# A change to a kernel

A Trainium2 kernel in Tile for eight cores. Each change is traced through the code before it is run; then its result is given, and at the end why.

## The reference

~~~python
import numpy as np
import jax
import jax.numpy as jnp
def _softmax(x, axis=-1):
    return jax.nn.softmax(x, axis=axis)
def _gelu(x):
    return jax.nn.gelu(x, approximate=True)
def _silu(x):
    return jax.nn.silu(x)
def _sigmoid(x):
    return jax.nn.sigmoid(x)
def _layernorm(x, axis=-1, eps=1e-05):
    m = jnp.mean(x, axis=axis, keepdims=True)
    v = jnp.var(x, axis=axis, keepdims=True)
    return (x - m) / jnp.sqrt(v + eps)
def _scatter_add(tgt, idx, src, axis=0):
    return tgt.at[idx].add(src)
def _segment_sum(src, seg, n):
    return jax.ops.segment_sum(src, seg, n)
kernel_name = 'mk_seq_postln_d1_jaxref_r8_d7400a'
def setup_float32(seed: int=0):
    np.random.seed(seed)
    _w = jnp.asarray
    def _L0_attn_setup():
        import jax, jax.numpy as jnp
        import numpy as np
        B, N, D, H = (8, 128, 128, 16)
        HD = D // H
        SCALE = HD ** (-0.5)
        key = jax.random.key(0)
        k1, k2, k3, k4, k5 = jax.random.split(key, 5)
        return {'x': jax.random.normal(k1, (B, N, D), dtype=jnp.float32), 'qkv_w': jax.random.normal(k2, (3 * D, D), dtype=jnp.float32) * 0.02, 'qkv_b': jax.random.normal(k3, (3 * D,), dtype=jnp.float32) * 0.02, 'fc_w': jax.random.normal(k4, (D, D), dtype=jnp.float32) * 0.02, 'fc_b': jax.random.normal(k5, (D,), dtype=jnp.float32) * 0.02}
    _L0_attn_in = _L0_attn_setup()
    def _L0_ffn_setup():
        import jax, jax.numpy as jnp
        import numpy as np
        D_IN, D_HID = (128, 512)
        def _ternary(key, shape):
            return jax.random.randint(key, shape, -1, 2).astype(jnp.float32)
        def _tlin(x, w, s):
            return jnp.einsum('bsi,oi->bso', x, w) * s
        key = jax.random.key(0)
        ks = jax.random.split(key, 12)
        inv = lambda fan: 1.0 / np.sqrt(fan).astype(np.float32)
        return {'x': jax.random.normal(ks[0], (4, 256, D_IN), dtype=jnp.float32), 'w1_w': _ternary(ks[1], (D_HID, D_IN)), 'w1_s': jax.random.uniform(ks[2], (D_HID,), dtype=jnp.float32) * inv(D_IN), 'w2_w': _ternary(ks[3], (D_HID, D_IN)), 'w2_s': jax.random.uniform(ks[4], (D_HID,), dtype=jnp.float32) * inv(D_IN), 'h1_w': _ternary(ks[5], (D_HID, D_HID)), 'h1_s': jax.random.uniform(ks[6], (D_HID,), dtype=jnp.float32) * inv(D_HID), 'h2_w': _ternary(ks[7], (D_HID, D_HID)), 'h2_s': jax.random.uniform(ks[8], (D_HID,), dtype=jnp.float32) * inv(D_HID), 'w3_w': _ternary(ks[9], (D_IN, D_HID)), 'w3_s': jax.random.uniform(ks[10], (D_IN,), dtype=jnp.float32) * inv(D_HID)}
    _L0_ffn_in = _L0_ffn_setup()
    _d = {'L0_attn_x': _L0_attn_in['x'], 'L0_attn_qkv_w': _L0_attn_in['qkv_w'], 'L0_attn_qkv_b': _L0_attn_in['qkv_b'], 'L0_attn_fc_w': _L0_attn_in['fc_w'], 'L0_attn_fc_b': _L0_attn_in['fc_b'], 'L0_ffn_w1_w': _L0_ffn_in['w1_w'], 'L0_ffn_w1_s': _L0_ffn_in['w1_s'], 'L0_ffn_w2_w': _L0_ffn_in['w2_w'], 'L0_ffn_w2_s': _L0_ffn_in['w2_s'], 'L0_ffn_h1_w': _L0_ffn_in['h1_w'], 'L0_ffn_h1_s': _L0_ffn_in['h1_s'], 'L0_ffn_h2_w': _L0_ffn_in['h2_w'], 'L0_ffn_h2_s': _L0_ffn_in['h2_s'], 'L0_ffn_w3_w': _L0_ffn_in['w3_w'], 'L0_ffn_w3_s': _L0_ffn_in['w3_s']}
    _x0 = _d['L0_attn_x']
    _d['L0_attn_x'] = jax.random.normal(jax.random.fold_in(jax.random.key(0), 1), (4, 512, 128), dtype=_x0.dtype)
    del _x0
    return _d
def reference_float32(L0_attn_x, L0_attn_qkv_w, L0_attn_qkv_b, L0_attn_fc_w, L0_attn_fc_b, L0_ffn_w1_w, L0_ffn_w1_s, L0_ffn_w2_w, L0_ffn_w2_s, L0_ffn_h1_w, L0_ffn_h1_s, L0_ffn_h2_w, L0_ffn_h2_s, L0_ffn_w3_w, L0_ffn_w3_s):
    def _L0_attn_ref(x, qkv_w, qkv_b, fc_w, fc_b):
        import jax, jax.numpy as jnp
        import numpy as np
        B, N, D, H = (8, 128, 128, 16)
        HD = D // H
        SCALE = HD ** (-0.5)
        b, n, d = x.shape
        qkv = (jnp.einsum('bnd,ed->bne', x, qkv_w) + qkv_b).reshape(b, n, H, 3 * HD)
        q, k, v = jnp.split(qkv, 3, axis=-1)
        q = q.transpose(0, 2, 1, 3)
        k = k.transpose(0, 2, 1, 3)
        v = v.transpose(0, 2, 1, 3)
        attn = jax.nn.softmax(jnp.einsum('bhqd,bhkd->bhqk', q, k) * SCALE, axis=-1)
        out = jnp.einsum('bhqk,bhkd->bhqd', attn, v)
        out = out.transpose(0, 2, 1, 3).reshape(b, n, d)
        return jnp.einsum('bnd,ed->bne', out, fc_w) + fc_b + x
    def _L0_ffn_ref(x, w1_w, w1_s, w2_w, w2_s, h1_w, h1_s, h2_w, h2_s, w3_w, w3_s):
        import jax, jax.numpy as jnp
        import numpy as np
        D_IN, D_HID = (128, 512)
        def _ternary(key, shape):
            return jax.random.randint(key, shape, -1, 2).astype(jnp.float32)
        def _tlin(x, w, s):
            return jnp.einsum('bsi,oi->bso', x, w) * s
        h = jax.nn.silu(_tlin(x, w1_w, w1_s)) * _tlin(x, w2_w, w2_s)
        h = jax.nn.gelu(_tlin(h, h1_w, h1_s), approximate=False)
        h = jax.nn.gelu(_tlin(h, h2_w, h2_s), approximate=False)
        return _tlin(h, w3_w, w3_s)
    x = L0_attn_x
    x = _layernorm(x + _L0_attn_ref(x, L0_attn_qkv_w, L0_attn_qkv_b, L0_attn_fc_w, L0_attn_fc_b), axis=-1)
    x = _layernorm(x + _L0_ffn_ref(x, L0_ffn_w1_w, L0_ffn_w1_s, L0_ffn_w2_w, L0_ffn_w2_s, L0_ffn_h1_w, L0_ffn_h1_s, L0_ffn_h2_w, L0_ffn_h2_s, L0_ffn_w3_w, L0_ffn_w3_s), axis=-1)
    return x
_drawn_inputs = setup_float32
def setup_float32(seed=0):
    import zlib
    import numpy as np
    out = dict(_drawn_inputs(seed))
    spreads = {}
    factors = {'L0_attn_qkv_w': 8.0,
     'L0_attn_qkv_b': 8.0,
     'L0_attn_fc_w': 8.0,
     'L0_attn_fc_b': 5.495,
     'L0_ffn_w1_w': 8.0,
     'L0_ffn_w1_s': 8.0,
     'L0_ffn_w2_w': 8.0,
     'L0_ffn_w2_s': 8.0,
     'L0_ffn_h1_w': 8.0,
     'L0_ffn_h1_s': 8.0,
     'L0_ffn_h2_w': 8.0,
     'L0_ffn_h2_s': 8.0,
     'L0_ffn_w3_w': 8.0,
     'L0_ffn_w3_s': 8.0}
    for name, (base, spread) in spreads.items():
        noise = np.random.default_rng([zlib.crc32(name.encode()), seed]).standard_normal(out[name].shape)
        drawn = base * np.exp(spread * noise) if base else spread * noise
        out[name] = jnp.asarray(drawn.astype(out[name].dtype))
    for name, factor in factors.items():
        out[name] = (out[name] * factor).astype(out[name].dtype)
    return out
def setup_inputs():
    return {k: jnp.asarray(v).astype(jnp.bfloat16) for k, v in setup_float32(0).items()}
def reference(**inputs):
    out = reference_float32(**{k: v.astype(jnp.float32) for k, v in inputs.items()})
    return jax.tree.map(lambda v: v.astype(jnp.bfloat16), out)
~~~

## The kernel

This version passes the check below.

~~~python
import contextlib
import math
import concourse.bass as bass
import concourse.tile as tile
from concourse import mybir
from concourse.libnrt import ArmIdentity
from concourse.kernels.custom_comms.operand import get_peer_info
AF = mybir.ActivationFunctionType
OP = mybir.AluOpType
AX = mybir.AxisListType
ENG = mybir.EngineType
F32 = mybir.dt.float32
BF = mybir.dt.bfloat16
SCALE = 8 ** -0.5
EPS = 1e-5
SHIFT = 70.0 / SCALE
ARMS = 128
GROW = 1.0234375
L_MIN = 1e-34
def input_shard_spec():
    batch = ("core_a", "core_b")
    spec = {"L0_attn_x": (batch, None, None)}
    for n in ("w1", "w2"):
        spec[f"L0_ffn_{n}_w"] = (batch, None)
        spec[f"L0_ffn_{n}_s"] = (batch,)
    for n in ("h1", "h2"):
        spec[f"L0_ffn_{n}_w"] = (batch, "hbm")
        spec[f"L0_ffn_{n}_s"] = (batch,)
    return spec
def _rank_addr(arm, r):
    want = arm.logical - arm.logical % 8 + r
    for k in range(ARMS):
        a = ArmIdentity(k, n=ARMS)
        if a.logical == want and a.pa.rid == arm.pa.rid:
            return a.pa
    raise ValueError(want)
def kernel(tc, ins, outs):
    nc = tc.nc
    out = outs[0]
    with tc.sbuf_pool(name="cst", bufs=1) as cst, tc.sbuf_pool(name="wrk", bufs=2) as wrk, \
            tc.sbuf_pool(name="pp", bufs=1) as pp, \
            tc.psum_pool(name="ps", bufs=2) as ps:
        order = {ENG.PE, ENG.Activation, ENG.DVE, ENG.Pool, ENG.SP}
        k = _Kernel(tc, nc, ins, cst, wrk, ps, pp)
        with contextlib.ExitStack() as spool:
            k.pss = spool.enter_context(tc.psum_pool(name="pss", bufs=2))
            with tc.manual_schedule(engines=order):
                k.start()
                k.front()
            with tc.manual_schedule(engines={ENG.Activation}):
                k.attend()
                spool.close()
                k.clear()
                with tc.collective(replica_groups=[list(range(8))], shared_outs=[k.every[:]], sems=1) as cc, \
                        tc.psum_pool(name="pst", bufs=4, reuse_waits="tile") as k.pst:
                    k.cc = cc
                    k.tail()
        o2 = out[:, :, :].rearrange("b (r p t) e -> p (b r) t e", r=2, p=128)
        nc.sync.dma_start(out=o2[:, 0], in_=k.mine[:])
        nc.sync.dma_start(out=o2[:, 1:8], in_=k.every[:, 1:8])
class _Kernel:
    def __init__(self, tc, nc, ins, cst, wrk, ps, pp):
        self.tc, self.nc, self.ins, self.cst, self.wrk, self.ps, self.pp = tc, nc, ins, cst, wrk, ps, pp
    def c(self, shape, name, dt=BF):
        return self.cst.tile(shape, dt, name=name)
    def ld(self, eng, shape, name, src):
        t = self.c(shape, name)
        eng.dma_start(out=t[:], in_=src)
        return t
    def start(self):
        nc, ins, g, v = self.nc, self.ins, self.nc.gpsimd, self.nc.vector
        self.hb = nc.tensor.partition_id() % 2
        x = ins["L0_attn_x"]
        self.xk = self.ld(nc.sync, [128, 2, 2, 128], "xk", x[0, :, :].rearrange("(h p t) d -> p h t d", h=2, p=128))
        self.wn = self.ld(nc.scalar, [96, 4, 128], "wn", ins["L0_attn_qkv_w"][:, :].rearrange("(c p) d -> p c d", p=96))
        nc.scalar.preload_act_table_set("natural_log_exp_and_others")
        col = lambda n: ins[n].rearrange("(p o) -> p o", p=128)
        self.brow0 = self.ld(nc.sync, [1, 384], "brow0", ins["L0_attn_qkv_b"].rearrange("(o e) -> o e", o=1))
        self.raw = self.c([128, 768], "raw")
        self.sraw = self.c([128, 4], "sraw")
        o = 0
        for i, n in enumerate(("w1", "w2", "h1", "h2")):
            w = ins[f"L0_ffn_{n}_w"]
            nc.sync.dma_start(out=self.raw[:, o:o + w.shape[1]], in_=w[:, :])
            o += w.shape[1]
        for i, n in enumerate(("w1", "w2", "h1", "h2")):
            nc.sync.dma_start(out=self.sraw[:, i:i + 1], in_=col(f"L0_ffn_{n}_s"))
        self.s3 = self.ld(nc.sync, [128, 1], "s3", col("L0_ffn_w3_s"))
        self.n3 = self.ld(nc.sync, [128, 512], "n3", ins["L0_ffn_w3_w"][:, :])
        self.vb = self.c([128, 128], "vb")
        self.fcb = self.c([128, 128], "fcb")
        vb = dict(out=self.vb[:, 0:1], in_=ins["L0_attn_qkv_b"].rearrange("(h s j) -> h j s", s=3, j=8)[:, :, 2])
        self.fcw = self.ld(nc.sync, [128, 128], "fcw", ins["L0_attn_fc_w"][:, :])
        self.zz = self.c([128, 512], "zz")
        v.memset(self.zz[:], 0.0)
        self.wTp = self.c([128, 2, 8, 32], "wTp")
        v.memset(self.wTp[:], 0.0)
        self.bpad = self.c([1, 8, 32], "bpad")
        v.memset(self.bpad[:], 0.0)
        v.memset(self.bpad[:, :, 16:18], -SHIFT)
        self.one1 = self.c([1, 128], "one1")
        v.memset(self.one1[:], 1.0)
        self.every = self.c([128, 8, 2, 128], "every")
        self.mine = self.c([128, 2, 128], "mine")
        self.x1T = self.c([128, 256], "x1T")
        self.r2 = [self.c([128, 2, 256], f"r2{i}") for i in range(2)]
        self.pt3 = [self.c([128, 1024], f"p{i}") for i in range(3)]
        self.ident = ident = self.c([128, 128], "ident")
        g.memset(ident[:], 0.0)
        hm = self.hm = self.c([128, 4, 2], "hm", F32)
        g.memset(hm[:], 1.0)
        spr = self.c([128, 4, 2], "spr", F32)
        g.memset(spr[:], 0.0)
        self.selN = self.c([128, 4, 32], "selN")
        g.memset(self.selN[:], 0.0)
        g.affine_select(out=ident[:], in_=ident[:], compare_op=OP.not_equal, fill=1.0, base=0,
                        pattern=[[-1, 128]], channel_multiplier=1)
        g.affine_select(out=hm[:], in_=hm[:], compare_op=OP.is_ge, fill=0.0, base=0,
                        pattern=[[-32, 4], [-8, 2]], channel_multiplier=1)
        g.affine_select(out=hm[:], in_=hm[:], compare_op=OP.is_ge, fill=0.0, base=7,
                        pattern=[[32, 4], [8, 2]], channel_multiplier=-1)
        g.affine_select(out=spr[:], in_=spr[:], compare_op=OP.not_equal, fill=1.0, base=-16,
                        pattern=[[-32, 4], [-1, 2]], channel_multiplier=1)
        g.tensor_scalar(self.selN[:, :, 16:18], hm[:], GROW, None, op0=OP.mult)
        self.tiny = self.c([128, 1], "tiny", F32)
        g.memset(self.tiny[:], 1e-30)
        self.eps = self.c([128, 1], "eps", F32)
        g.memset(self.eps[:], EPS)
        self.lm = self.c([128, 3], "lm", F32)
        self.lrow = self.c([128, 16, 9], "lrow")
        g.memset(self.lrow[:], 0.0)
        g.memset(self.lrow[0:1, :, 8:9], 1e-37)
        self.row01 = self.c([128, 128], "row01")
        g.memset(self.row01[:], 0.0)
        g.memset(self.row01[0:2], 1.0)
        self.nhalf = self.c([128, 1], "nhalf", F32)
        g.memset(self.nhalf[:], -0.5)
        self.vaug = self.c([128, 4, 16, 9], "vaug")
        g.memset(self.vaug[:, :, :, 8:9], 1.0)
        hs = self.c([128, 8], "hs")
        g.tensor_tensor(hs[:], hm[:].rearrange("p g j -> p (g j)"), spr[:].rearrange("p g j -> p (g j)"), op=OP.add)
        self.mk = self.c([128, 8, 128], "mk")
        g.tensor_copy(self.mk[:], hs[:].unsqueeze(2).to_broadcast([128, 8, 128]))
        self.kneg = self.c([128, 1], "kneg", F32)
        v.tensor_reduce(out=self.kneg[:], in_=spr[:].rearrange("p g j -> p (g j)"), axis=AX.X, op=OP.add, negate=True)
        for z in (self.vb, self.fcb):
            v.memset(z[:], 0.0)
        nc.sync.dma_start(**vb)
        nc.sync.dma_start(out=self.fcb[:, 0:1], in_=col("L0_attn_fc_b"))
    def dummy(self, k, n=256):
        for _ in range(k):
            self.nc.tensor.matmul(self.dm[:, 0:n], lhsT=self.zz[:, 0:128], rhs=self.zz[:, 0:n], start=True, stop=True)
    def front(self):
        nc, ps, wrk, v, a, pe = self.nc, self.ps, self.wrk, self.nc.vector, self.nc.scalar, self.nc.tensor
        ident, wTp, vaug = self.ident, self.wTp, self.vaug
        self.dmk = None
        self.sp, self.pt, self.o, self.ab, self.on, self.y, self.oT, self.x1, self.dg = {}, {}, {}, {}, {}, {}, {}, {}, {}
        self.th, self.u, self.bs, self.g, self.r1, self.h = {}, {}, {}, {}, {}, {}
        self.dm = ps.tile([128, 512], F32, name="dm", tag="o")
        pe.matmul(self.dm[:, 0:256], lhsT=self.zz[:, 0:128], rhs=self.zz[:, bass.ds(self.hb * 256, 256)], start=True, stop=True)
        self.dummy(3)
        xp = ps.tile([128, 512], BF, name="xp", tag="m")
        for i in range(4):
            pe.transpose(xp[:, i * 128:(i + 1) * 128], self.xk[:, i // 2, i % 2, :], ident[:])
        self.xT = xT = self.c([128, 576], "xT")
        v.memset(xT[:, 512:576], 0.0)
        v.tensor_copy(xT[:, 0:512], xp[:])
        a.copy(self.bpad[:, :, 0:16].rearrange("o h (a j) -> o h a j", a=2),
               self.brow0[:].rearrange("o (h a s j) -> o s h a j", a=2, s=3, j=8)[:, 0])
        wp = [ps.tile([128, 192], BF, name="wp0", tag="m"), self.pss.tile([128, 192], BF, name="wp1", tag="s")]
        for i in range(4):
            pe.transpose(wp[i // 2][:, 96 * (i % 2):96 * (i % 2) + 96], self.wn[:, i, :], ident[0:96, 0:96])
        qp0 = ps.tile([128, 258], F32, name="qp0", tag="o")
        for i in range(2):
            pe.matmul(qp0[:, 256 + i:257 + i], lhsT=self.bpad[:, 4 * i:4 * i + 4].rearrange("o g r -> o (g r)"),
                      rhs=self.one1[:, 0:1], start=True, stop=True)
        wpv = [w[:].rearrange("d (h a s j) -> d s h a j", a=2, s=3, j=8) for w in wp]
        wto = lambda q, i: wTp[:, q, 4 * i:4 * i + 4, 0:16].rearrange("d h (a j) -> d h a j", a=2)
        v.tensor_copy(wto(1, 0), wpv[0][:, 1])
        a.copy(wto(0, 0), wpv[0][:, 0])
        v.tensor_copy(wto(1, 1), wpv[1][:, 1])
        v.tensor_copy(wto(0, 1), wpv[1][:, 0])
        bcol = self.bcol = self.c([128, 2], "bcol", F32)
        v.tensor_copy(bcol[:], qp0[:, 256:258])
        wTv = self.c([128, 128], "wTv")
        for i in range(2):
            a.copy(wTv[:, 64 * i:64 * i + 64].rearrange("d (h j) -> d h j", j=8),
                   wp[i][:].rearrange("d (h s j) -> d s h j", s=3, j=8)[:, 2])
        kT = self.kT = [self.c([128, 512], f"kT{i}") for i in range(2)]
        qm = self.qm = [[self.c([128, 2, 4, 128], f"qm{i}{t}") for t in range(2)] for i in range(2)]
        selN = self.selN[:].rearrange("p g r -> p (g r)")
        def projk(i, dst):
            pe.matmul(dst, lhsT=wTp[:, 1, 4 * i:4 * i + 4].rearrange("d g r -> d (g r)"), rhs=xT[:, 0:512], start=True, stop=True)
        def projq(i, dst):
            pe.matmul(dst, lhsT=wTp[:, 0, 4 * i:4 * i + 4].rearrange("d g r -> d (g r)"),
                      rhs=xT[:, bass.ds(self.hb * 256, 256)], start=True, stop=True)
        def qfin(i, t, src, ct):
            xq = wrk.tile([128, 128], BF, name=f"xq{i}{t}", tag="xq")
            if i == 0:
                v.scalar_tensor_tensor(out=xq[:], in0=src, scalar=bcol[:, 0:1], in1=ct, op0=OP.add, op1=OP.add)
            else:
                v.tensor_tensor(xq[:], src, ct, op=OP.add)
            for hq in range(2):
                v.tensor_tensor(qm[i][t][:, hq], xq[:].unsqueeze(1).to_broadcast([128, 4, 128]),
                                self.mk[:, 4 * hq:4 * hq + 4], op=OP.mult)
        qsq = [self.c([128, 256], f"qsq{i}") for i in range(2)]
        ksq = [self.c([128, 512], f"ksq{i}") for i in range(2)]
        k2 = [self.c([128, 1], f"k2{i}", F32) for i in range(2)]
        kp = self.pss.tile([128, 2, 512], F32, name="kp", tag="s")
        projk(0, kp[:, 0])
        projq(0, qp0[:, 0:256])
        vp = self.pss.tile([128, 2, 512], F32, name="vp", tag="s")
        projk(1, vp[:, 1])
        kn = ps.tile([128, 512], F32, name="kn0", tag="m")
        for w in (slice(0, 256), slice(256, 512)):
            a.activation(ksq[0][:, w], kp[:, 0, w], AF.Square)
            pe.matmul(kn[:, w], lhsT=selN, rhs=ksq[0][:, w], start=True, stop=True)
        a.activation(qsq[0][:], qp0[:, 0:256], AF.Square, bias=bcol[:, 0:1])
        a.activation(kT[0][:], kp[:, 0], AF.Identity, bias=self.kneg[:])
        qn0 = ps.tile([128, 256], F32, name="qn0", tag="m")
        pe.matmul(qn0[:], lhsT=selN, rhs=qsq[0][:], start=True, stop=True)
        v.tensor_reduce(out=k2[0][:], in_=kn[:], axis=AX.X, op=OP.max)
        v.tensor_scalar(kT[1][:], vp[:, 1], self.kneg[:], None, op0=OP.add)
        qp1 = ps.tile([128, 256], F32, name="qp1", tag="m")
        projq(1, qp1[:])
        self.dummy(2)
        for kt in range(4):
            pe.matmul(vp[:, 0, kt * 128:(kt + 1) * 128], lhsT=xT[:, kt * 128:(kt + 1) * 128], rhs=wTv[:], start=True, stop=True)
        lq = [self.c([128, 128], f"lq{t}", F32) for t in range(2)]
        ct = [self.c([128, 128], f"ct{t}") for t in range(2)]
        for t in range(2):
            a.activation(lq[t][:], qn0[:, 128 * t:128 * t + 128], AF.Ln, bias=self.tiny[:], scale=k2[0][:])
            a.activation(ct[t][:], lq[t][:], AF.Exp, scale=0.5)
        a.copy(vaug[:, :, :, 0:8], vp[:, 0].rearrange("p (k h j) -> p k h j", k=4, j=8))
        a.activation(ksq[1][:], kT[1][:], AF.Square)
        self.consts2()
        self.dummy(2)
        self.wprep()
        qfin(0, 0, qp0[:, 0:128], ct[0][:])
        self.S(0)
        self.S(1)
        self.oinit(0)
        self.wevac()
        qs1 = self.c([128, 256], "qs1", F32)
        v.tensor_scalar(qs1[:], qp1[:], bcol[:, 1:2], None, op0=OP.add)
        v.tensor_tensor(qsq[1][:], qs1[:], qs1[:], op=OP.mult)
        kn1 = ps.tile([128, 512], F32, name="kn1", tag="m")
        pe.matmul(kn1[:], lhsT=selN, rhs=ksq[1][:], start=True, stop=True)
        qn1 = ps.tile([128, 256], F32, name="qn1", tag="m")
        pe.matmul(qn1[:], lhsT=selN, rhs=qsq[1][:], start=True, stop=True)
        v.tensor_reduce(out=k2[1][:], in_=kn1[:], axis=AX.X, op=OP.max)
        qk1 = self.c([128, 256], "qk1", F32)
        v.tensor_scalar(qk1[:], qn1[:], k2[1][:], 1e-30, op0=OP.mult, op1=OP.add)
        qfin(0, 1, qp0[:, 128:256], ct[1][:])
        self.share()
        self.attend = lambda: self._attend(locals_)
        locals_ = dict(qfin=qfin, qk1=qk1, qs1=qs1)
    def _attend(self, d):
        ps, v, a, pe = self.ps, self.nc.vector, self.nc.scalar, self.nc.tensor
        qfin, qk1, qs1 = (d[n] for n in "qfin qk1 qs1".split())
        ct1 = self.c([128, 256], "ct1")
        def guard_s1():
            a.activation(qk1[:], qk1[:], AF.Ln)
            a.activation(ct1[:], qk1[:], AF.Exp, scale=0.5)
        def qfin1(t):
            return lambda: qfin(1, t, qs1[:, 128 * t:128 * t + 128], ct1[:, 128 * t:128 * t + 128])
        acts = {2: guard_s1}
        def bias():
            self.bprep()
            qfin1(1)()
            self.bevac()
        def ys():
            self.yalloc()
            self.ypre()
        fill = {
            1: [self.fcprep], 2: [bias], 3: [qfin1(0), self.w3prep], 6: [ys],
            7: [lambda: self.norm(1), lambda: self.low(1)], 8: [lambda: self.onT(1)],
            9: [lambda: self.fc(1), lambda: self.stats(1)], 10: [lambda: self.diag(1, self.rs)],
            11: [lambda: self.norm(0), lambda: self.x1t(1), lambda: self.low(0)],
            12: [lambda: self.keep(1)], 14: [lambda: self.keep(2), lambda: self.x1t(0)],
        }
        pre = {12: [lambda: self.onT(0)]}
        first = {11: [lambda: self.AV(11)], 13: [lambda: self.fc(0), lambda: self.ln1(0)]}
        with self.tc.manual_schedule(engines={ENG.PE, ENG.Activation, ENG.DVE, ENG.Pool}):
            for n in range(16):
                self.EX(n)
                if n in acts:
                    acts[n]()
                for f in first.get(n, []):
                    f()
                if n + 2 < 16:
                    self.S(n + 2)
                for f in pre.get(n, []):
                    f()
                if n < 15 and n != 11:
                    self.AV(n)
                for f in fill.get(n, []):
                    f()
    def tail(self):
        nc = self.nc
        nc.scalar.preload_act_table_set("gelu_and_others")
        with self.tc.manual_schedule(engines={ENG.PE, ENG.Activation, ENG.DVE, ENG.Pool}):
            self._tail()
        self.redo()
        self.send()
    def _tail(self):
        A, B = 0, 1
        nc = self.nc
        self.AV(15)
        self.norm(2)
        self.low(2)
        self.la(A)
        self.lb(A)
        self.tp[2] = self.dmk[:, 448:512]
        nc.vector.tensor_copy(self.bs[A][:, 0:1], self.part(A, 0, self.ab[A][1]))
        self.onT(2)
        self.fc(2)
        self.tanh(A, 0), self.prod1(A, 0), self.tanh(A, 2), self.prod1(A, 2)
        self.side(A, 2), self.side(A, 3)
        self.prod2(A, 0), self.prod2(A, 2)
        self.tanh(A, 1)
        self.stats(2)
        self.tanh(A, 3), self.side(A, 1)
        self.ycopy(2)
        self.diag(2, self.rs)
        self.prod1(A, 1), self.prod1(A, 3), self.prod2(A, 1), self.prod2(A, 3)
        self.keep(1)
        for k in 0, 2, 1:
            self.hl(A, "h1", (k,))
        self.x1t(2, evac=False)
        nc.scalar.copy(self.x1T[:, self.col[2]], self.xtp[2])
        self.hl(A, "h1", (3,))
        self.flag()
        self.la(B), self.lb(B)
        self.gelu(A, "h1", (0, 1))
        self.tanh(B, 0), self.tanh(B, 1)
        self.gelu(A, "h1", (2, 4))
        self.prod1(B, 0), self.prod1(B, 1), self.prod2(B, 0), self.prod2(B, 1)
        for k in 0, 1, 2:
            self.hl(A, "h2", (k,))
        self.flag2()
        self.hl(B, "h1", (0, 1)), self.hl(B, "h1", (2, 3))
        self.gelu(B, "h1")
        self.hl(A, "h2", (3,))
        self.hl(B, "h2", (0, 1)), self.hl(B, "h2", (2, 3))
        self.gelu(A, "h2"), self.gelu(B, "h2")
        self.count()
        f = [self.fin(0), self.fin(1)]
        self.ln2(f)
    def clear(self):
        e = self.every[:].rearrange("p r t d -> p (r t d)")
        self.nc.gpsimd.tensor_scalar(e[:, 0:512], self.allw[:, 7, 0:512], 0.0, None, op0=OP.mult)
        for w in range(1, 4):
            self.nc.gpsimd.tensor_copy(e[:, 512 * w:512 * w + 512], e[:, 0:512])
    def flag(self):
        nc, wrk = self.nc, self.wrk
        lm = wrk.tile([128, 1], F32, name="lmin", tag="lmin")
        nc.vector.tensor_reduce(out=lm[:], in_=self.lm[:], axis=AX.X, op=OP.min)
        self.ok = wrk.tile([128, 1], BF, name="ok", tag="ok")
        nc.vector.tensor_scalar(self.ok[:], lm[:], L_MIN, None, op0=OP.is_ge)
    def flag2(self):
        nc = self.nc
        nc.tensor.matmul(self.cp, lhsT=self.ones[:], rhs=self.ok[:], start=True, stop=True)
        self.cnt = self.wrk.tile([1, 1], mybir.dt.int32, name="cnt", tag="cnt")
        nc.vector.tensor_copy(self.cnt[:], self.cp[0:1])
    def count(self):
        engines = [ENG.PE, ENG.Activation, ENG.DVE, ENG.Pool]
        self.good = self.nc.values_load(self.cnt[0:1, 0:1], engines=engines, min_val=0, max_val=128)
    def redo(self):
        tc, nc, wrk = self.tc, self.nc, self.wrk
        mine2 = self.c([128, 2, 128], "mine2")
        with tc.If(self.good < 128):
            for t in range(3):
                self.exact(t)
                self.norm(t, paired=False)
            self.yalloc()
            self.ypre()
            for t in range(3):
                self.onT(t, paired=False)
                self.fc(t)
                self.lnx(t, self.y[t], "a")
                self.diag(t, self.rx, 1.0)
                x1 = wrk.tile([128, 128], BF, name=f"xx1{t}", tag="ys")
                nc.vector.tensor_copy(x1[:], self.y[t][:, 0:128])
                self.x1[t] = x1[:]
                self.x1t(t)
            for t in range(2):
                self.la(t), self.lb(t)
                for fn in self.tanh, self.side, self.prod1, self.prod2:
                    for i in range(len(self.parts[t])):
                        if t == 0 or fn != self.side:
                            fn(t, i)
                for name in "h1", "h2":
                    self.hl(t, name, (0, 1)), self.hl(t, name, (2, 3))
                    self.gelu(t, name)
            for t in range(2):
                f = self.fin(t)
                self.lnx(t, f, "b")
                nc.vector.tensor_scalar(mine2[:, t], f[:, 0:128], self.rx[:], None, op0=OP.mult)
            nc.gpsimd.tensor_copy(self.mine[:], mine2[:])
    def lnx(self, t, y, nm):
        nc, wrk = self.nc, self.wrk
        j2 = wrk.tile([128, 130], BF, name=f"xj{nm}{t}", tag="j2")
        y = y[:, 0:min(130, y.shape[1])]
        self.rx = wrk.tile([128, 1], F32, name=f"rx{nm}{t}", tag="rs")
        nc.scalar.activation(j2[:, 0:y.shape[1]], y, AF.Square, scale=128 ** -0.5, accum_out=self.rx[:])
        nc.scalar.activation(self.rx[:], self.rx[:], AF.Ln)
        nc.scalar.activation(self.rx[:], self.rx[:], AF.Exp, scale=-0.5)
    def exact(self, t):
        nc, wrk, pe, v = self.nc, self.wrk, self.nc.tensor, self.nc.vector
        o = self.ps.tile([128, 512], F32, name=f"xo{t}", tag="o")
        ov = self.o[t] = o[:, 0:144].rearrange("p (h j) -> p h j", j=9)
        for st in range(2):
            qp = self.ps.tile([128, 128], F32, name=f"xqp{t}{st}", tag="m")
            pe.matmul(qp[:], lhsT=self.wTp[:, 0, 4 * st:4 * st + 4].rearrange("d g r -> d (g r)"),
                      rhs=self.xT[:, bass.ds(self.hb * 256 + self.off[t], 128)], start=True, stop=True)
            qs = wrk.tile([128, 128], BF, name=f"xqs{t}{st}", tag="xqs")
            v.tensor_scalar(qs[:], qp[:], self.bcol[:, st:st + 1], SCALE, op0=OP.add, op1=OP.mult)
            qh = wrk.tile([128, 8, 128], BF, name=f"xqh{t}{st}", tag="xqh")
            v.tensor_tensor(qh[:], qs[:].unsqueeze(1).to_broadcast([128, 8, 128]),
                            self.hm[:].rearrange("p g j -> p (g j)").unsqueeze(2).to_broadcast([128, 8, 128]), op=OP.mult)
            for i in range(0, 8, 2):
                nm = wrk.tile([128, 2], F32, name=f"xm{t}{st}{i}", tag="xm")
                p = wrk.tile([128, 2, 512], BF, name=f"xp{t}{st}{i}", tag="xp")
                tp = self.pst.tile([128, 2, 4, 128], BF, name=f"xt{t}{st}{i}", tag="t")
                pT = wrk.tile([128, 2, 4, 128], BF, name=f"xpT{t}{st}{i}", tag="xpT")
                for j in range(2):
                    s = self.pst.tile([128, 512], F32, name=f"xs{t}{st}{i}{j}", tag="t")
                    pe.matmul(s[:], lhsT=qh[:, i + j], rhs=self.kT[st][:], start=True, stop=True)
                    v.tensor_reduce(out=nm[:, j:j + 1], in_=s[:], axis=AX.X, op=OP.max, negate=True)
                    nc.scalar.activation(p[:, j], s[:], AF.Exp, bias=nm[:, j:j + 1])
                    for k in range(4):
                        pe.transpose(tp[:, j, k], p[:, j, 128 * k:128 * k + 128], self.ident[:])
                v.tensor_copy(pT[:], tp[:])
                for j in range(2):
                    h = 8 * st + i + j
                    for k in range(4):
                        pe.matmul(ov[:, h], lhsT=pT[:, j, k], rhs=self.vaug[:, k, h], start=(k == 0 and h == 0),
                                  stop=(k == 3), skip_group_check=True)
    @staticmethod
    def bf(val):
        m, e = math.frexp(val)
        return math.ldexp(round(m * 256) / 256, e)
    def consts2(self):
        g, s = self.nc.gpsimd, self
        s.cen = s.c([128, 128], "cen")
        g.tensor_scalar(s.cen[:], s.ident[:], 1.0 / 128, None, op0=OP.subtract)
        s.cen2 = s.c([128, 130], "cen2")
        g.memset(s.cen2[:, 128:130], 0.0)
        g.tensor_scalar(s.cen2[:, 0:128], s.cen[:], 2.0, None, op0=OP.mult)
        s.wt = {}
        f = s.c([128, 4], "sf", F32)
        g.tensor_copy(f[:], s.sraw[:])
        s.ws = s.c([128, 768], "ws")
        for i, (lo, hi) in enumerate(((0, 128), (128, 256), (256, 512), (512, 768))):
            g.tensor_scalar(s.ws[:, lo:hi], s.raw[:, lo:hi], f[:, i:i + 1], 0.5 if i == 1 else 1.0, op0=OP.mult, op1=OP.mult)
        f3 = s.c([128, 1], "sf3", F32)
        g.tensor_copy(f3[:], s.s3[:])
        s.w3s = s.c([128, 512], "ws3")
        g.tensor_scalar(s.w3s[:], s.n3[:], f3[:], None, op0=OP.mult)
        s.brow = s.c([128, 130], "brow")
        g.memset(s.brow[:, 128:130], 0.0)
        for c, val in ((128, (64 * EPS) ** 0.5), (129, -(64 * EPS) ** 0.5)):
            hi = s.bf(val)
            g.memset(s.brow[0:2, c:c + 1], val - hi)
            g.memset(s.brow[0:1, c:c + 1], hi)
        s.ones = s.c([128, 128], "ones")
        g.memset(s.ones[:], 1.0)
        s.dup = s.c([128, 64], "dup")
        g.tensor_tensor(s.dup[:], s.ident[:, 0:64], s.ident[:, 64:128], op=OP.add)
        s.onz = [s.c([128, 16, 8], f"onz{i}") for i in range(2)]
        s.oTz = [s.c([128, 128], f"oTz{i}") for i in range(2)]
        for z in s.onz + s.oTz:
            g.memset(z[:], 0.0)
    def wprep(self):
        nc = self.nc
        p = self.ps.tile([128, 5, 128], BF, name="pw", tag="m")
        nc.tensor.transpose(p[:, 0], self.ws[:, bass.ds(self.hb * 128, 128)], self.ident[:])
        for i in range(4):
            nc.tensor.transpose(p[:, 1 + i], self.ws[:, 256 + 128 * i:384 + 128 * i], self.ident[:])
        self.myw = self.c([128, 640], "myw")
        self.pw = p
    def wevac(self):
        self.nc.vector.tensor_copy(self.myw[:], self.pw[:].rearrange("p i f -> p (i f)"))
    def share(self):
        tc = self.tc
        self.allw = self.c([128, 8, 640], "allw")
        with tc.collective(replica_groups=[list(range(8))], shared_outs=[self.allw[:]], sems=1) as cc:
            cc.remote_dma_broadcast_einops(self.allw[:], self.myw[:], remote_sem=cc.sems[0], repeat="R p f -> S p R f")
            cc.wait_inc(cc.sems[0], 16, acquire=[self.allw[:]])
    def w12(self, i, c):
        return self.allw[:, 2 * c + i, 0:128]
    def wh(self, name, k, c):
        o = (128 if name == "h1" else 384) + 128 * (k % 2)
        return self.allw[:, 2 * c + k // 2, o:o + 128]
    off = (0, 128, 192)
    col = (slice(0, 128), slice(128, 192), slice(192, 256))
    batch = (slice(0, 192), slice(192, 256))
    chunks = [(t, st, h, k) for t, st, hs in ((0, 0, 2), (1, 0, 1), (1, 1, 1), (0, 1, 2), (2, 0, 1), (2, 1, 1))
              for h in range(hs) for k in (0, 1)]
    def S(self, n):
        t, st, hq, kp = self.chunks[n]
        sp = self.sp[n] = self.pss.tile([128, 1024], F32, name=f"s{n}", tag="s")
        qm = self.qm[st]
        for kk in range(2):
            k0 = (2 * kp + kk) * 128
            dst = sp[:, 512 * kk:512 * kk + 512]
            if t == 0:
                rhs = qm[0][:, hq]
                dst = dst.rearrange("p (h q) -> p h q", h=4)
            else:
                o = self.off[t] - 128
                rhs = qm[1][:].rearrange("p a g q -> p (a g) q")[:, :, o:o + 64]
                dst = dst.rearrange("p (h q) -> p h q", h=8)
            self.nc.tensor.matmul(dst, lhsT=self.kT[st][:, k0:k0 + 128], rhs=rhs, start=True, stop=True)
    def EX(self, n):
        self.pt[n] = self.pt3[n % 3]
        self.nc.scalar.activation(self.pt[n][:], self.sp[n][:], AF.Exp, scale=SCALE)
    def oinit(self, t):
        n = 2 if t else 1
        o = self.ps.tile([128, 512], F32, name=f"o{t}", tag="o")[:, 0:144 * n]
        self.nc.tensor.matmul(o.rearrange("p (t h j) -> p t h j", t=n, j=9), lhsT=self.row01[:],
                              rhs=self.lrow[:].unsqueeze(1).to_broadcast([128, n, 16, 9]), start=True, stop=False, skip_group_check=True)
        for i in range(n):
            self.o[t + i] = o[:, 144 * i:144 * i + 144].rearrange("p (h j) -> p h j", j=9)
    def keep(self, k):
        if self.dmk is None:
            self.dmk = self.ps.tile([128, 512], F32, name="dmk", tag="o")
        for _ in range(k):
            self.nc.tensor.matmul(self.dmk[:, 0:448], lhsT=self.zz[:, 0:128], rhs=self.zz[:, 0:448], start=True, stop=True)
    def AV(self, n):
        t, st, hq, kp = self.chunks[n]
        if t not in self.o:
            self.oinit(t)
        ov = self.o[t]
        step = 2 if t else 1
        for kk in range(2):
            for i in range(4):
                h = 8 * st + 4 * hq + step * i
                kt = 2 * kp + kk
                q0 = 512 * kk + 128 * i
                self.nc.tensor.matmul(ov[:, h:h + step], lhsT=self.pt[n][:, q0:q0 + 128], rhs=self.vaug[:, kt, h:h + step],
                                      start=False, stop=(kt == 3), skip_group_check=True)
    def fcprep(self):
        nc, ps = self.nc, self.ps
        fp = ps.tile([128, 128], F32, name="fp", tag="m")
        nc.tensor.matmul(fp[:], lhsT=self.fcw[:], rhs=self.cen[:], start=True, stop=True)
        fcT = self.wt["fc"] = self.c([128, 128], "fcT")
        nc.vector.tensor_copy(fcT[:], fp[:])
    def bprep(self):
        nc, ps = self.nc, self.ps
        bp = ps.tile([128, 128], F32, name="bp", tag="m")
        nc.tensor.matmul(bp[:], lhsT=self.vb[:], rhs=self.wt["fc"][:], start=True, stop=False)
        nc.tensor.matmul(bp[:], lhsT=self.fcb[:], rhs=self.cen[:], start=False, stop=True)
        self.bp = bp
    def bevac(self):
        self.nc.vector.tensor_copy(self.brow[:, 0:128], self.bp[:])
    def w3prep(self):
        nc = self.nc
        p = self.ps.tile([128, 4, 128], F32, name="p3", tag="m")
        w3 = self.w3s
        for k in range(4):
            nc.tensor.matmul(p[:, k], lhsT=w3[:, 128 * k:128 * k + 128], rhs=self.cen[:], start=True, stop=True)
        w = self.wt["3"] = self.c([128, 4, 128], "T3")
        nc.vector.tensor_copy(w[:], p[:])
    def norm(self, t, paired=True):
        nc, wrk = self.nc, self.wrk
        ov = self.o[t]
        rc = wrk.tile([128, 16, 1], F32, name=f"rc{t}", tag="rc")
        nc.vector.reciprocal(rc[:], ov[:, :, 8:9])
        if t and paired:
            on = self.on[t] = self.onz[t - 1]
            for i in range(2):
                r = slice(64 * i, 64 * i + 64)
                nc.vector.tensor_tensor(on[r, i::2], ov[r, i::2, 0:8], rc[r, i::2].to_broadcast([64, 8, 8]), op=OP.mult)
        else:
            on = self.on[t] = wrk.tile([128, 16, 8], BF, name=f"on{t}", tag=f"on{t}")
            nc.vector.tensor_tensor(on[:], ov[:, :, 0:8], rc[:].to_broadcast([128, 16, 8]), op=OP.mult)
    def low(self, t):
        ov = self.o[t]
        self.nc.vector.tensor_reduce(out=self.lm[:, t:t + 1], in_=ov[:, :, 8], axis=AX.X, op=OP.min)
    def yalloc(self):
        yb = self.yb = self.ps.tile([128, 512], F32, name="y", tag="m")
        self.y = {t: yb[:, 130 * t:130 * t + 130] for t in range(3)}
        sc = self.ps.tile([128, 512], F32, name="scr", tag="m")
        self.cp = sc[:, 0:1]
        self.tp = {0: sc[:, 0:128], 1: sc[:, 256:320], 2: sc[:, 384:448]}
        self.xtp = {0: sc[:, 128:256], 1: sc[:, 320:384], 2: sc[:, 448:512]}
    def ypre(self):
        mm = self.nc.tensor.matmul
        yb = self.yb[:, 0:390].rearrange("p (t e) -> p t e", t=3)
        mm(yb, lhsT=self.row01[:], rhs=self.brow[:].unsqueeze(1).to_broadcast([128, 3, 130]), start=True, stop=False,
           skip_group_check=True)
        for t in range(3):
            mm(self.y[t], lhsT=self.xT[:, bass.ds(self.hb * 256 + self.off[t], 128)], rhs=self.cen2[:],
               start=False, stop=False, skip_group_check=True)
    def onT(self, t, paired=True, evac=True):
        nc, wrk, tp = self.nc, self.wrk, self.tp[t]
        on = self.on[t][:].rearrange("p h j -> p (h j)")
        oT = self.oT[t] = self.oTz[t - 1] if t else wrk.tile([128, 128], BF, name=f"oT{t}", tag="oT")
        w = 64 if t else 128
        nc.tensor.matmul(tp, lhsT=on, rhs=self.dup[:] if t and paired else self.ident[:, 0:w], start=True, stop=True)
        self.oTe = lambda: nc.vector.tensor_copy(oT[:, 0:w], tp)
        if evac:
            self.oTe()
    def fc(self, t):
        self.nc.tensor.matmul(self.y[t][:, 0:128], lhsT=self.oT[t][:], rhs=self.wt["fc"][:], start=False, stop=True, skip_group_check=True)
    def rstd(self, t, y, nm):
        wrk = self.wrk
        ss = wrk.tile([128, 1], F32, name=f"ss{nm}{t}", tag="ss")
        self.square(y, ss[:])
        return self.pow(t, ss[:], nm)
    def ycopy(self, t):
        ys = self.wrk.tile([128, 128], BF, name=f"ys{t}", tag="ys")
        self.nc.scalar.copy(ys[:], self.y[t][:, 0:128])
        self.x1[t] = ys[:]
    def pow(self, t, ss, nm):
        rs = self.wrk.tile([128, 1], F32, name=f"rs{nm}{t}", tag="rs")
        self.nc.gpsimd.tensor_tensor(rs[:], ss, self.nhalf[:], op=OP.pow)
        return rs
    def diag(self, t, rs, gain=(128 / 130) ** 0.5):
        dg = self.dg[t] = self.wrk.tile([128, 128], BF, name=f"dg{t}", tag="dg")
        if t < 2:
            self.nc.vector.tensor_scalar(dg[:], self.ident[:], rs[:], gain, op0=OP.mult, op1=OP.mult)
        else:
            self.nc.gpsimd.tensor_scalar(dg[:, 0:64], self.ident[:, 0:64], rs[:], None, op0=OP.mult)
    def stats(self, t):
        nc, wrk = self.nc, self.wrk
        if t < 2:
            st = wrk.tile([128, 6], F32, name=f"st{t}", tag="st")
            nc.vector.bn_stats(st[:], self.y[t])
            mv = wrk.tile([128, 2], F32, name=f"mv{t}", tag="mv")
            nc.vector.bn_aggr(mv[:], st[:])
            self.rs = self.pow(t, mv[:, 1:2], "a")
            ys = wrk.tile([128, 128], BF, name=f"ys{t}", tag="ys")
            nc.vector.tensor_copy(ys[:], self.y[t][:, 0:128])
            self.x1[t] = ys[:]
        else:
            self.rs = self.rstd(t, self.y[t], "a")
    def ln1(self, t):
        self.stats(t)
        self.diag(t, self.rs)
    def x1t(self, t, evac=True):
        nc, tp, w = self.nc, self.xtp[t], 64 if t else 128
        nc.tensor.matmul(tp, lhsT=self.x1[t], rhs=self.dg[t][:, 0:w], start=True, stop=True)
        if evac:
            self.x1e(t)
    def x1e(self, t):
        self.nc.vector.tensor_copy(self.x1T[:, self.col[t]], self.xtp[t])
    parts = ([(k, k + 1) for k in range(4)], [(0, 2), (2, 4)])
    def la(self, t):
        w = self.batch[t].stop - self.batch[t].start
        if t == 0:
            a = [self.pst.tile([128, 2, w], F32, name=f"a{t}{hf}", tag="t") for hf in range(2)]
            b = [self.pst.tile([128, 2, w], F32, name=f"b{t}{hf}", tag="t") for hf in range(2)]
            b = [x[:] for x in b]
        else:
            a = [self.pst.tile([128, 2, w], F32, name=f"a{t}{hf}", tag="t") for hf in range(2)]
            b = self.ps.tile([128, 4, w], F32, name=f"b{t}", tag="m")
            b = [b[:, 0:2], b[:, 2:4]]
        self.ab[t] = a, b, w
        new = lambda n, dt: self.wrk.tile([128, 4, w], dt, name=f"{n}{t}", tag=f"{n}{t}")
        self.th[t] = new("th", F32)
        self.u[t], self.bs[t], self.g[t], self.r1[t] = (new(n, BF) for n in ("u", "bs", "g", "r1"))
        self.l12(t, 0, a)
    def lb(self, t):
        self.l12(t, 1, self.ab[t][1])
    def l12(self, t, i, dst):
        for k in range(4):
            self.nc.tensor.matmul(dst[k // 2][:, k % 2], lhsT=self.w12(i, k), rhs=self.x1T[:, self.batch[t]], start=True, stop=True)
    def part(self, t, i, p=None):
        lo, hi = self.parts[t][i]
        if p is None:
            return slice(lo, hi)
        return p[lo // 2][:, lo % 2:lo % 2 + hi - lo]
    def tanh(self, t, i):
        self.nc.scalar.activation(self.th[t][:, self.part(t, i)], self.part(t, i, self.ab[t][0]), AF.Tanh, scale=0.5)
    def side(self, t, i):
        self.nc.scalar.copy(self.bs[t][:, self.part(t, i)], self.part(t, i, self.ab[t][1]))
    def prod1(self, t, i):
        s = self.part(t, i)
        self.nc.vector.scalar_tensor_tensor(out=self.u[t][:, s], in0=self.th[t][:, s], scalar=1.0, in1=self.part(t, i, self.ab[t][0]),
                                            op0=OP.add, op1=OP.mult)
    def prod2(self, t, i):
        s = self.part(t, i)
        b = self.bs[t][:, s] if t == 0 else self.part(t, i, self.ab[t][1])
        self.nc.vector.tensor_tensor(self.g[t][:, s], self.u[t][:, s], b, op=OP.mult)
    def hl(self, t, name, ks):
        if 0 in ks:
            w = self.batch[t].stop - self.batch[t].start
            pools = ((self.ps, "o"),) * 2 if (t, name) == (0, "h1") else ((self.pst, "t"),) * 2
            self.h[t, name] = [p.tile([128, 2, w], F32, name=f"h{name}{t}{hf}", tag=g) for hf, (p, g) in enumerate(pools)]
        src = self.g[t] if name == "h1" else self.r1[t]
        for hf in range(2):
            for k in ks:
                for c in range(2):
                    self.nc.tensor.matmul(self.h[t, name][hf][:, c], lhsT=self.wh(name, k, 2 * hf + c), rhs=src[:, k],
                                          start=(k == 0 and c == 0), stop=(k == 3), skip_group_check=True)
    def gelu(self, t, name, cuts=(0, 2, 4)):
        spans = [(0, 1), (1, 2)] if cuts == (0, 1) else list(zip(cuts, cuts[1:]))
        for lo, hi in spans:
            dst = self.r1[t][:, lo:hi] if name == "h1" else self.r2[lo // 2][:, lo % 2:lo % 2 + hi - lo, self.batch[t]]
            self.nc.scalar.activation(dst, self.h[t, name][lo // 2][:, lo % 2:lo % 2 + hi - lo], AF.Gelu)
    def fin(self, t):
        nc = self.nc
        tok = slice(128 * t, 128 * t + 128)
        f = self.ps.tile([128, 129], F32, name=f"f{t}", tag="o")
        nc.vector.memset(f[:, 128:129], (128 * EPS) ** 0.5)
        nc.tensor.matmul(f[:, 0:128], lhsT=self.x1T[:, tok], rhs=self.cen[:], start=True, stop=False)
        for k in range(4):
            nc.tensor.matmul(f[:, 0:128], lhsT=self.r2[k // 2][:, k % 2, tok], rhs=self.wt["3"][:, k], start=False, stop=(k == 3))
        return f
    def ln2(self, f):
        nc, wrk = self.nc, self.wrk
        ss = wrk.tile([128, 2], F32, name="ssb", tag="ssb")
        rs = wrk.tile([128, 2], F32, name="rsb", tag="rsb")
        for t in range(2):
            self.square(f[t][:], ss[:, t:t + 1])
        nc.gpsimd.tensor_tensor(rs[:], ss[:], self.nhalf[:].to_broadcast([128, 2]), op=OP.pow)
        nc.vector.tensor_scalar(self.mine[:, 0], f[0][:, 0:128], rs[:, 0:1], None, op0=OP.mult)
        nc.scalar.activation(self.mine[:, 1], f[1][:, 0:128], AF.Copy, scale=rs[:, 1:2])
    def square(self, y, ss):
        j = self.wrk.tile([128, 130], BF, name="jsq", tag="j2")
        self.nc.scalar.activation(j[:, 0:y.shape[1]], y, AF.Square, scale=128 ** -0.5, accum_out=ss)
    def send(self):
        tc, cc, every, mine = self.tc, self.cc, self.every, self.mine
        for arm in tc.SwitchCoreId([ENG.Pool], n=ARMS):
            r = arm.logical % 8
            if r != 0:
                pi = get_peer_info(arm.pa, _rank_addr(arm, 0))
                cc.remote_dma(every[:, r], mine[:], remote_sem=cc.sems[0], pid=pi.peer_pid,
                              routing_id=pi.peer_routing_id, dma_engine_mask=pi.peer_dma_mask)
            else:
                tot = sum(bin(get_peer_info(_rank_addr(arm, k), arm.pa).peer_dma_mask).count("1") for k in range(1, 8))
                cc.wait_entry_barrier(synchronizes=[every[:]])
                cc.wait_inc(cc.sems[0], tot, acquire=[every[:]])
~~~

## The check

Each version is built for the chip and then run in the instruction-level simulator with its race detector on. The run must end, and the outputs must be finite and agree with the reference within bounds. A version can fail by a data race, a semaphore race, a deadlock, NaN or inf, wrong values, a read of memory that it has not written, or a refusal by the build. The simulator fills memory that was never written with NaN and refuses most reads of bytes that still belong to an earlier tile. Tile gives a tile its slot at its first write; tiles of one tag take their slots in the order in which the code first writes them, while other ready work may be reordered; a deadlock over slots is found when the kernel is built. The race detector takes semaphore waits and drains, with what follows from them, as order. Queue order serves between TensorE's matmuls and transposes, except in the row-tile case below; on another engine it does not order a compute instruction's write after an earlier compute instruction's read, whatever the distance. It also counts as data races, when nothing orders them, two engines on one PSUM bank and 32-partition quadrant, reads included; two matmuls from different row tiles of one tiling mode into one bank and quadrant; and two Pool instructions in which different Q7 cores both read or both write the same 16 partitions, the cores being counted from each operand's start partition. A wait on an engine's compute instruction covers its earlier compute instructions. Most reads of SBUF or PSUM bytes last written under another tensor's name are refused, padding included.

## Change 1, to the kernel above

~~~diff
--- before.py
+++ after.py
@@ -275,21 +275,19 @@
         fill = {
             1: [self.fcprep], 2: [bias], 3: [qfin1(0), self.w3prep], 6: [ys],
             7: [lambda: self.norm(1), lambda: self.low(1)], 8: [lambda: self.onT(1)],
-            9: [lambda: self.fc(1), lambda: self.stats(1)], 10: [lambda: self.diag(1, self.rs)],
-            11: [lambda: self.norm(0), lambda: self.x1t(1), lambda: self.low(0)],
+            9: [lambda: self.fc(1), lambda: self.norm(0, cut=(0, 12)), lambda: self.stats(1)], 10: [lambda: self.diag(1, self.rs)],
+            11: [lambda: self.norm(0, cut=(12, 16)), lambda: self.x1t(1), lambda: self.low(0)],
             12: [lambda: self.keep(1)], 14: [lambda: self.keep(2), lambda: self.x1t(0)],
         }
-        pre = {12: [lambda: self.onT(0)]}
-        first = {11: [lambda: self.AV(11)], 13: [lambda: self.fc(0), lambda: self.ln1(0)]}
+        pre = {12: [lambda: self.onT(0)], 13: [lambda: self.ln1(0)]}
+        mid = {13: lambda: self.fc(0)}
         with self.tc.manual_schedule(engines={ENG.PE, ENG.Activation, ENG.DVE, ENG.Pool}):
             for n in range(16):
                 self.EX(n)
                 if n in acts:
                     acts[n]()
-                for f in first.get(n, []):
-                    f()
                 if n + 2 < 16:
-                    self.S(n + 2)
+                    self.S(n + 2, mid.get(n))
                 for f in pre.get(n, []):
                     f()
                 if n < 15 and n != 11:
@@ -309,11 +307,12 @@
         self.AV(15)
         self.norm(2)
         self.low(2)
-        self.la(A)
-        self.lb(A)
+        self.la(A, early=(0, 1))
         self.tp[2] = self.dmk[:, 448:512]
         nc.vector.tensor_copy(self.bs[A][:, 0:1], self.part(A, 0, self.ab[A][1]))
+        self.lb(A, (2,))
         self.onT(2)
+        self.lb(A, (3,))
         self.fc(2)
         self.tanh(A, 0), self.prod1(A, 0), self.tanh(A, 2), self.prod1(A, 2)
         self.side(A, 2), self.side(A, 3)
@@ -498,12 +497,14 @@
     batch = (slice(0, 192), slice(192, 256))
     chunks = [(t, st, h, k) for t, st, hs in ((0, 0, 2), (1, 0, 1), (1, 1, 1), (0, 1, 2), (2, 0, 1), (2, 1, 1))
               for h in range(hs) for k in (0, 1)]
-    def S(self, n):
+    def S(self, n, mid=None):
         t, st, hq, kp = self.chunks[n]
         sp = self.sp[n] = self.pss.tile([128, 1024], F32, name=f"s{n}", tag="s")
         qm = self.qm[st]
         for kk in range(2):
             k0 = (2 * kp + kk) * 128
+            if kk == 1 and mid:
+                mid()
             dst = sp[:, 512 * kk:512 * kk + 512]
             if t == 0:
                 rhs = qm[0][:, hq]
@@ -563,19 +564,21 @@
             nc.tensor.matmul(p[:, k], lhsT=w3[:, 128 * k:128 * k + 128], rhs=self.cen[:], start=True, stop=True)
         w = self.wt["3"] = self.c([128, 4, 128], "T3")
         nc.vector.tensor_copy(w[:], p[:])
-    def norm(self, t, paired=True):
+    def norm(self, t, paired=True, cut=(0, 16)):
         nc, wrk = self.nc, self.wrk
         ov = self.o[t]
-        rc = wrk.tile([128, 16, 1], F32, name=f"rc{t}", tag="rc")
-        nc.vector.reciprocal(rc[:], ov[:, :, 8:9])
+        lo, hi = cut
+        rc = wrk.tile([128, 16, 1], F32, name=f"rc{t}{lo}", tag="rc")
+        nc.vector.reciprocal(rc[:, lo:hi], ov[:, lo:hi, 8:9])
         if t and paired:
             on = self.on[t] = self.onz[t - 1]
             for i in range(2):
                 r = slice(64 * i, 64 * i + 64)
                 nc.vector.tensor_tensor(on[r, i::2], ov[r, i::2, 0:8], rc[r, i::2].to_broadcast([64, 8, 8]), op=OP.mult)
         else:
-            on = self.on[t] = wrk.tile([128, 16, 8], BF, name=f"on{t}", tag=f"on{t}")
-            nc.vector.tensor_tensor(on[:], ov[:, :, 0:8], rc[:].to_broadcast([128, 16, 8]), op=OP.mult)
+            if lo == 0:
+                self.on[t] = wrk.tile([128, 16, 8], BF, name=f"on{t}", tag=f"on{t}")
+            nc.vector.tensor_tensor(self.on[t][:, lo:hi], ov[:, lo:hi, 0:8], rc[:, lo:hi].to_broadcast([128, hi - lo, 8]), op=OP.mult)
     def low(self, t):
         ov = self.o[t]
         self.nc.vector.tensor_reduce(out=self.lm[:, t:t + 1], in_=ov[:, :, 8], axis=AX.X, op=OP.min)
@@ -648,7 +651,7 @@
     def x1e(self, t):
         self.nc.vector.tensor_copy(self.x1T[:, self.col[t]], self.xtp[t])
     parts = ([(k, k + 1) for k in range(4)], [(0, 2), (2, 4)])
-    def la(self, t):
+    def la(self, t, early=()):
         w = self.batch[t].stop - self.batch[t].start
         if t == 0:
             a = [self.pst.tile([128, 2, w], F32, name=f"a{t}{hf}", tag="t") for hf in range(2)]
@@ -662,11 +665,12 @@
         new = lambda n, dt: self.wrk.tile([128, 4, w], dt, name=f"{n}{t}", tag=f"{n}{t}")
         self.th[t] = new("th", F32)
         self.u[t], self.bs[t], self.g[t], self.r1[t] = (new(n, BF) for n in ("u", "bs", "g", "r1"))
+        self.l12(t, 1, b, early)
         self.l12(t, 0, a)
-    def lb(self, t):
-        self.l12(t, 1, self.ab[t][1])
-    def l12(self, t, i, dst):
-        for k in range(4):
+    def lb(self, t, ks=range(4)):
+        self.l12(t, 1, self.ab[t][1], ks)
+    def l12(self, t, i, dst, ks=range(4)):
+        for k in ks:
             self.nc.tensor.matmul(dst[k // 2][:, k % 2], lhsT=self.w12(i, k), rhs=self.x1T[:, self.batch[t]], start=True, stop=True)
     def part(self, t, i, p=None):
         lo, hi = self.parts[t][i]
~~~

### Trace

1. The diff in order.
   - `fill[9]` gains `norm(0, cut=(0, 12))`, and `fill[11]` becomes `norm(0, cut=(12, 16))`. They touch PSUM tile o0, tag "rc" and on0.
   - `first` is deleted. It held `AV(11)` and, at 13, `fc(0)` and `ln1(0)`. `ln1(0)` moves to `pre[13]`, and `fc(0)` moves to `mid[13]`. The loop over `first` goes.
   - `_tail`: `la(A, early=(0, 1))`, then `lb(A, (2,))` and `lb(A, (3,))` around `onT(2)`.
   - `S` gets `mid`, which runs between its two matmuls.
   - `norm` gets `cut`, and the rc name gains `{lo}`.
   - `la`, `lb` and `l12` get chunk lists, over pool pst tag "t" (4 slots).

2. Chunk table, needed for the cuts. Expanding `chunks`: n=0..3 are t=0 heads 0-7; 4,5 are t=1 st=0; 6,7 are t=1 st=1. 8,9 are (0,1,0,k), which is heads 8-11. 10,11 are (0,1,1,k), which is heads 12-15. 12..15 are t=2. For n=10, kp=0 gives kt 0,1; for n=11, kp=1 gives kt 2,3.

3. Is the first cut early? At n=9 the loop runs `AV(9)` before `fill[9]`, so heads 8-11 have kt 0..3, and heads 0-7 were finished at n=3. `rc[:, 0:12]` is written and then read over the same range. `on[0][:, 0:12]` is written into a fresh on0 tile. VectorE reads o0 while TensorE goes on to `AV(10)` in the same bank. Both are tracked tiles, so generated waits separate the two engines on that bank. The first cut reads finished sums.

4. Second cut, n=11, heads 12-15. Which instructions wrote them? Running the loop by hand with the new code:
   - n=10: `EX(10)`, `S(12)`, `AV(10)`: heads 12-15 receive kt 0,1.
   - n=11: `EX(11)`, `S(13, None)`, and `pre.get(11)` is empty. Next comes the unchanged context line `if n < 15 and n != 11:`, which is false. Then `fill[11]`: `norm(0, cut=(12, 16))`, `x1t(1)`, `low(0)`.
   - n=12: `AV(12)` is t=2.
   The only issue of `AV(11)` in the old code was `first = {11: [lambda: self.AV(11)], ...}`, and that line is gone. `_tail` issues only `AV(15)`. No call to `AV(11)` remains, so kt 2,3 never reach heads 12-15 of t=0.

5. Does that give a read of unwritten memory instead? `oinit(0)` writes all 144 columns of o0 with `start=True`, and `AV(10)` adds to columns 108..143. The data is written and finite, and the missing `stop=True` concerns groups under `skip_group_check=True`. The sum in column 8 of each head is positive after `AV(10)`, so the reciprocal is finite. `pt[11]`, in pt3[2], is written by `EX(11)`, never read, and overwritten by `EX(14)`. ScalarE writing twice is tracked like any other pair.

6. Could the fallback repair it? `redo` recomputes exactly if `good < 128`, and `flag` tests `lm >= L_MIN` with 1e-34. The exponent is SCALE·(q·k) minus a guard near SCALE·|q||k|max, plus 70. With weights of spread 0.16 over 128 inputs, q and k entries are about 1.8. |q| is then about 5 and |k|max about 10, so the guard is about 18. Even an opposed key has an exponent near 70 − 36 = 34. Half the keys leave l far above 1e-34. The flag stays good and `redo` is skipped.

7. Size of the error: 128 of each core's 256 own tokens have 4 of 16 heads normalised over only 256 of 512 keys. Both numerator and denominator are partial, so each such head returns the softmax average over the wrong half. Logits have a spread of several units, so attention is peaked and the dropped half often holds the main key. v is about 1.8; 32 such columns through fc_w of spread 0.16 give a shift of order 1 against a residual 2x of order 2. LayerNorm does not cancel that. The error goes on through the FFN into the output.

8. The moved `fc(0)` and `ln1(0)`: at n=13, `S(15, mid)` issues its first matmul, then `fc(0)` into y[0], then its second. oT(0) comes from `pre[12]`. `ln1(0)` follows in `pre[13]`, after `fc(0)`. `dg[0]` and `x1[0]` exist before `x1t(0)` at n=14. `self.rs` from `stats(1)` is consumed at n=10, before `ln1(0)` replaces it.

9. Slots of tag "o": o0, o1, o2 (first write in `AV(12)`), then dmk at fill 12. o2 needs o0's slot, which is freed after `norm(0)` and `low(0)` at n=11. No cycle. Tag "rc" has two slots for short-lived tiles, each read directly after its write.

10. Tail: `l12(A, 1, b, (0, 1))` writes both halves of b[0]; then a[0] and a[1]; then `lb` writes k=2 and k=3 of b[1]. All four chunks are covered once. The VectorE copy of `part(A, 0, ...)` reads b[0] chunk 0, already written. First-write order is b0, a0, a1, b1 in four slots. B's two a tiles then take slots whose readers precede them in the code. In `redo` and for B, `early=()` leaves the old full lists. `start=True` on k=3 clears only bits, and k=2's single matmul is already complete.

11. Operands: `to_broadcast([128, hi - lo, 8])` gives 12 and 4 heads, matching the slices. One PSUM input per VectorE instruction, with rc in SBUF. Legal.

12. Weighing: the one fault found is the vanished `AV(11)`, certain on every schedule. It raises no build complaint, race or NaN; it changes finite numbers by a large amount. The moved reads and slot orders each close. The forecast is wrong values.

Verdict before the run: it gives wrong values (chance of passing: 3 in 100).

### Result

The version gave wrong values.

~~~text
AssertionError: relative error 2.431685e-01 > 2e-2
assert 0.2431685273821903 < 0.02
~~~

## Trying a fix

Step 4 of the trace found it. The message's relative error 2.431685e-01, against the bound 2e-2, is consistent with heads 12-15 lacking `AV(11)`. The repair must issue it before `fill[11]`; dropping `n != 11` from the guard does so, after `S(13)`, without bringing back `first`.

~~~diff
--- before.py
+++ after.py
@@ -291,5 +291,5 @@
                 for f in pre.get(n, []):
                     f()
-                if n < 15 and n != 11:
+                if n < 15:
                     self.AV(n)
                 for f in fill.get(n, []):
~~~

`AV(11)` now follows `EX(11)` and `S(13)` and precedes `norm(0, cut=(12, 16))` and `low(0)`, so heads 12-15 get all four key tiles. No tile is added: o0 is already live, and o2 is still first written by `AV(12)`. The remaining risk is a fault in the split norm, `mid` or the early matmuls of `la` that wrong values hid; the waits on tracked tiles and four slots of tag "t" make that unlikely. Chance of passing: 93 in 100.

The patched version passed the check.

The pass confirms that the missing `AV(11)` was the fault; the patched version was not run on a chip. The patch cures it and gives up no part of the change; an entry for 11 in `pre` would serve equally. The forecast's "o2 is still first written by `AV(12)`" is false: `AV(4)` calls `oinit(1)`, whose single tile holds both `self.o[1]` and `self.o[2]`.

## Why change 1 failed

The deciding rule comes from the code: a head's numerator and its column 8 are complete only after `AV` has added all four key tiles. Before the change, the entry for 11 in `first` supplied the one call that `n != 11` kept out of the ordinary place, so the two lines held only as a pair.

A chip would be harmed equally, since the matmuls are absent from the program; not run there.

The trace in hindsight. Step 4 decided it, by running n=11 and finding no remaining call to `AV(11)`.

Step 9 is false in "o2 (first write in `AV(12)`)": that call allocates nothing. Its "o2 needs o0's slot" is false too: `dmk`, first written by `keep(1)` at n=12, takes it after `norm(0)` and `low(0)`.

Steps 6 and 7 rest on estimated magnitudes. The result confirms a large error and fits an untriggered `redo`, but prints neither the flag nor the sums. The patched version's pass settles, for this check, the doubts about the split `norm`, `mid` and the reordered `la`/`lb` taken together; no run tested any of them alone.

To carry over. When a special-case call list is deleted from an unrolled loop, look for the guard that skipped the ordinary call for that index, and count that each chunk's accumulation is still issued exactly once before its consumer.
